# A change to a kernel

A Trainium2 kernel in Tile for eight cores. Each change is traced through the code before it is run; then its result is given, and at the end why.

## The inputs

From the reference program:

~~~python
kernel_name = 'mk_cond_seq_d2_seqx_r8_b96f96'
~~~

The reference program's inputs, by name, type and shape, before any split over the cores:

~~~text
x: bfloat16 [2, 512, 144]
cond_1152: bfloat16 [2, 144]
L0_cond_ln1_w: bfloat16 [144]
L0_cond_ln1_b: bfloat16 [144]
L0_cond_wq: bfloat16 [144, 144]
L0_cond_wk: bfloat16 [144, 144]
L0_cond_wv: bfloat16 [144, 144]
L0_cond_wo: bfloat16 [144, 144]
L0_cond_wo_b: bfloat16 [144]
L0_cond_ln2_w: bfloat16 [144]
L0_cond_ln2_b: bfloat16 [144]
L0_cond_fc1_w: bfloat16 [144, 576]
L0_cond_fc1_b: bfloat16 [576]
L0_cond_fc2_w: bfloat16 [576, 144]
L0_cond_fc2_b: bfloat16 [144]
L0_cond_ada_w: bfloat16 [144, 864]
L0_cond_ada_b: bfloat16 [864]
L1_cond_w_adaln: bfloat16 [144, 864]
L1_cond_b_adaln: bfloat16 [864]
L1_cond_w_qkv: bfloat16 [144, 432]
L1_cond_b_qkv: bfloat16 [432]
L1_cond_w_proj: bfloat16 [144, 144]
L1_cond_b_proj: bfloat16 [144]
L1_cond_w_gate: bfloat16 [144, 4]
L1_cond_w1: bfloat16 [4, 144, 576]
L1_cond_b1: bfloat16 [4, 576]
L1_cond_w2: bfloat16 [4, 576, 144]
L1_cond_b2: bfloat16 [4, 144]
~~~

## The kernel

This version passes the check below.

~~~python
from concourse import mybir, bass
BF = mybir.dt.bfloat16
FP = mybir.dt.float16
F32 = mybir.dt.float32
I32 = mybir.dt.int32
ACT = mybir.ActivationFunctionType
OP = mybir.AluOpType
AX = mybir.AxisListType
ENG = mybir.EngineType
D = 144
H = 16
HD = 9
HID = 576
C2 = 72
NE = 4
LNEXP = "natural_log_exp_and_others"
PAIRS = [(g, hf) for g in range(4) for hf in range(2)]
NSUB = 32
SHIFT = 60.0
ONE2 = 0.007826805114746094
RS_LIMIT = 1.0e30
W_NORM, W_TR, W_EV, W_GL, W_LN3 = 2, 1, 2, 2, 6
W_IF = (3, 3)
W_LN = (1, 3)
def input_shard_spec():
    return {
        "x": ("core_a", None, None),
        "cond_1152": ("core_a", None),
    }
def kernel(tc, ins, outs):
    with (
        tc.tile_pool(name="cst", bufs=1) as cst,
        tc.tile_pool(name="wrk", bufs=2) as wrk,
        tc.tile_pool(name="pbuf", bufs=6) as pbuf,
        tc.tile_pool(name="pss", bufs=2, space=bass.MemoryType.PSUM) as pss,
        tc.tile_pool(name="pst", bufs=2, space=bass.MemoryType.PSUM) as pst,
        tc.tile_pool(name="psq", bufs=1, space=bass.MemoryType.PSUM) as psq,
        tc.tile_pool(name="psa", bufs=1, space=bass.MemoryType.PSUM) as psa,
    ):
        q_v = tc.nc.vector.snap(tc.nc.vector.partition_id() % 4)
        q_p = tc.nc.tensor.snap((tc.nc.tensor.partition_id() % 4) * 128)
        pa_ = tc.nc.scalar.partition_id()
        slots = [tc.nc.scalar.snap((pa_ // 4) * 4 + (pa_ + 1 + i) % 4) for i in range(3)]
        with tc.manual_schedule(engines={ENG.PE, ENG.DVE, ENG.Activation, ENG.Pool, ENG.SP}):
            body(tc, ins, outs, cst, wrk, pbuf, pss, pst, psq, psa, q_v, q_p, slots)
def body(tc, ins, outs, cst, wrk, pbuf, pss, pst, psq, psa, q_v, q_p, slots):
    nc = tc.nc
    out = outs[0]
    V, S, G, PE, SP = nc.vector, nc.scalar, nc.gpsimd, nc.tensor, nc.sync
    def T(shape, dt=FP, name=None):
        return cst.tile(shape, dt, name=name)
    def s_tile():
        return pss.tile([128, 1024], F32, name="s", tag="s")
    def st_tile(dt=F32):
        if dt == F32:
            return pst.tile([128, 512], F32, name="st", tag="st")
        return pst.tile([128, 1024], FP, name="sth", tag="st")
    def pq_tile():
        return psq.tile([128, 512], F32, name="pq", tag="pq")
    def acc_tile():
        return psa.tile([128, 512], F32, name="acc", tag="acc")
    row = lambda ap: ap.rearrange("(o n) -> o n", o=1)
    colv = lambda ap: ap.rearrange("(c p) -> p c", p=C2)
    k72 = lambda ap: ap.rearrange("(c p) n -> p c n", p=C2)
    def kr(c):
        return C2 + 1 if c == 0 else C2
    xall = T([128, 4, D], BF, name="xall")
    cT = T([C2, 2], BF, name="cT")
    ada0 = T([C2 + 1, 2, 6 * D], BF, name="ada0")
    ada1 = T([C2 + 1, 2, 6 * D], BF, name="ada1")
    wq0 = T([C2, 2, D], BF, name="wq0")
    wk0 = T([C2, 2, D], BF, name="wk0")
    wv0 = T([128, 2, D], BF, name="wv0")
    lnp = T([C2, 4, 2], BF, name="lnp")
    wo0 = T([C2 + 1, 2, D], BF, name="wo0")
    f1 = T([128, 2, HID], BF, name="f1")
    f2 = T([128, 5, D], BF, name="f2")
    wqkv = T([128, 2, 3 * D], BF, name="wqkv")
    wo1 = T([C2 + 1, 2, D], BF, name="wo1")
    wg = T([C2, 2, NE], BF, name="wg")
    w1 = T([128, 2, NE, HID], BF, name="w1")
    w2 = T([128, NE, 5, D], BF, name="w2")
    ident = T([128, 128], name="ident")
    G.memset(ident[:], 0.0)
    G.affine_select(
        out=ident[:], in_=ident[:], compare_op=OP.not_equal, fill=1.0, base=0, pattern=[[-1, 128]],
        channel_multiplier=1,
    )
    G.memset(f1[64:128].rearrange("p c n -> p (c n)").bitcast(F32), 0.0)
    G.memset(wqkv[64:128].rearrange("p c n -> p (c n)").bitcast(F32), 0.0)
    zt = T([128, 512], name="zt")
    V.memset(zt[:].bitcast(F32), 0.0)
    sl8 = T([C2, 8, 2], F32, name="sl8")
    V.memset(sl8[:], 0.0)
    V.tensor_copy(sl8[:, 6:7, 0:1], sl8[:, bass.ds(q_v, 1), 1:2])
    V.memset(wv0[64:128].rearrange("p c n -> p (c n)").bitcast(F32), 0.0)
    adw0 = k72(ins["L0_cond_ada_w"][:, :])
    SP.dma_start(out=xall[:], in_=ins["x"][0].rearrange("(p q) d -> p q d", q=4))
    S.dma_start(out=cT[:], in_=colv(ins["cond_1152"][0]))
    SP.dma_start(out=ada0[0:C2, :, 0 : 2 * D], in_=adw0[:, :, 0 : 2 * D])
    S.preload_act_table_set(LNEXP)
    SP.dma_start(out=lnp[:, 0, :], in_=colv(ins["L0_cond_ln1_w"][:]))
    SP.dma_start(out=ada0[C2 : C2 + 1, 0, :], in_=row(ins["L0_cond_ada_b"][:]))
    SP.dma_start(out=lnp[:, 1, :], in_=colv(ins["L0_cond_ln1_b"][:]))
    SP.dma_start(out=ada0[0:C2, :, 2 * D :], in_=adw0[:, :, 2 * D :])
    SP.dma_start(out=wk0[:], in_=k72(ins["L0_cond_wk"][:, :]))
    SP.dma_start(out=wq0[:], in_=k72(ins["L0_cond_wq"][:, :]))
    SP.dma_start(out=wv0[0:C2], in_=k72(ins["L0_cond_wv"][:, :]))
    SP.dma_start(out=lnp[:, 2, :], in_=colv(ins["L0_cond_ln2_w"][:]))
    SP.dma_start(out=lnp[:, 3, :], in_=colv(ins["L0_cond_ln2_b"][:]))
    SP.dma_start(out=wo0[0:C2], in_=k72(ins["L0_cond_wo"][:, :]))
    SP.dma_start(out=wo0[C2 : C2 + 1, 0, :], in_=row(ins["L0_cond_wo_b"][:]))
    SP.dma_start(out=f1[0:C2], in_=k72(ins["L0_cond_fc1_w"][:, :]))
    SP.dma_start(out=f1[C2 : C2 + 1, 0, :], in_=row(ins["L0_cond_fc1_b"][:]))
    SP.dma_start(out=f2[:, 0:4, :], in_=ins["L0_cond_fc2_w"][0:512, :].rearrange("(k p) n -> p k n", p=128))
    SP.dma_start(out=f2[0:64, 4, :], in_=ins["L0_cond_fc2_w"][512:576, :])
    SP.dma_start(out=f2[64:65, 4, :], in_=row(ins["L0_cond_fc2_b"][:]))
    SP.dma_start(out=ada1[0:C2], in_=k72(ins["L1_cond_w_adaln"][:, :]))
    SP.dma_start(out=ada1[C2 : C2 + 1, 0, :], in_=row(ins["L1_cond_b_adaln"][:]))
    SP.dma_start(out=wqkv[0:C2], in_=k72(ins["L1_cond_w_qkv"][:, :]))
    SP.dma_start(out=wqkv[C2 : C2 + 1, 0, :], in_=row(ins["L1_cond_b_qkv"][:]))
    SP.dma_start(out=wo1[0:C2], in_=k72(ins["L1_cond_w_proj"][:, :]))
    SP.dma_start(out=wo1[C2 : C2 + 1, 0, :], in_=row(ins["L1_cond_b_proj"][:]))
    SP.dma_start(out=wg[:], in_=k72(ins["L1_cond_w_gate"][:, :]))
    for e in range(NE):
        SP.dma_start(
            out=w2[:, e, 0:4, :], in_=ins["L1_cond_w2"][e, 0:512, :].rearrange("(k p) n -> p k n", p=128)
        )
    SP.dma_start(out=w2[0:64, :, 4, :], in_=ins["L1_cond_w2"][:, 512:576, :].rearrange("e p n -> p e n"))
    SP.dma_start(out=w2[64:65, :, 4, :], in_=ins["L1_cond_b2"][:, :].rearrange("(o e) n -> o e n", o=1))
    ident_one = T([128, 1], name="ident_one")
    V.memset(ident_one[:], 1.0)
    sc = T([C2 + 1, 2], name="sc")
    V.memset(sc[64 : C2 + 1, :], 1.0)
    hmask = T([128, 4, NSUB], name="hmask")
    G.memset(hmask[:], 1.0 / 3.0)
    G.affine_select(
        out=hmask[:], in_=hmask[:], compare_op=OP.is_ge, fill=0.0, base=0, pattern=[[-32, 4], [0, NSUB]],
        channel_multiplier=1,
    )
    G.affine_select(
        out=hmask[:], in_=hmask[:], compare_op=OP.is_ge, fill=0.0, base=HD - 1, pattern=[[32, 4], [0, NSUB]],
        channel_multiplier=-1,
    )
    bmask = T([128, 4], name="bmask")
    G.memset(bmask[:], 1.0)
    G.affine_select(
        out=bmask[:], in_=bmask[:], compare_op=OP.is_ge, fill=0.0, base=0, pattern=[[-32, 4]], channel_multiplier=1
    )
    G.affine_select(
        out=bmask[:], in_=bmask[:], compare_op=OP.is_ge, fill=0.0, base=31, pattern=[[32, 4]], channel_multiplier=-1
    )
    wkp = [T([128, 2, H, 32], BF, name="wkp%d" % l) for l in range(2)]
    wqp = [T([128, 2, H, 32], BF, name="wqp%d" % l) for l in range(2)]
    sB = T([C2 + 1, 2, 128], name="sB")
    eps = T([128, 2], F32, name="eps")
    V.memset(eps[:, 0:1], 1e-5)
    V.memset(eps[:, 1:2], 1e-6)
    z32 = lambda t: t[:].rearrange("p c h d -> p (c h d)").bitcast(F32)
    V.memset(z32(wkp[0]), 0.0)
    V.memset(wkp[0][64 : C2 + 1, 0, :, HD], 3.0)
    V.memset(wkp[0][64 : C2 + 1, 0, :, HD + 1], -3.0 * SHIFT)
    V.memset(wkp[0][64:C2, 0, :, HD : HD + 2], 0.0)
    G.memset(z32(wqp[0]), 0.0)
    G.memset(wqp[0][64 : C2 + 1, 0, :, HD + 1], 1.0)
    G.memset(wqp[0][64:C2, 0, :, HD + 1], 0.0)
    hT0 = T([128, 2, 512], name="hT0")
    def hpad(eng, t, c1=True):
        f32 = lambda ap: ap.bitcast(F32)
        eng.memset(f32(t[64:128, :, :].rearrange("p c n -> p (c n)")), 0.0)
        if c1:
            eng.memset(t[64 : C2 + 1, 0, :], 1.0)
    Ms = [T([128, 4, 4, 32], name="M%d" % l) for l in range(2)]
    for m_ in Ms:
        G.memset(m_[:].rearrange("p a b c -> p (a b c)").bitcast(F32), 0.0)
    xh = T([128, 4, D], name="xh")
    xown = T([128, 1, D], F32, name="xown")
    for i in range(3):
        S.copy(sl8[:, 7:8, 0:1], sl8[:, bass.ds(slots[i], 1), 1:2])
    mv = T([128, 4, 2], F32, name="mv0")
    rs0 = T([128, 4], F32, name="rs0")
    sts6 = T([128, 4, 6], F32, name="sts6")
    cc_ = T([C2, 2], F32, name="cc_")
    se = T([C2, 2], F32, name="se")
    V.tensor_scalar(out=cc_[:], in0=cT[:], scalar1=-80.0, scalar2=None, op0=OP.max)
    S.activation(se[:], cc_[:], ACT.Exp, scale=-1.0)
    for c in range(2):
        S.copy(hT0[64:128, c, :], zt[64:128, :])
    V.bn_stats(sts6[:, 0, :], xall[:, 0, :])
    V.bn_stats(sts6[:, 1, :], xall[:, 1, :])
    V.tensor_scalar(out=se[:], in0=se[:], scalar1=1.0, scalar2=None, op0=OP.add)
    V.bn_stats(sts6[:, 2, :], xall[:, 2, :])
    V.reciprocal(se[:], se[:])
    V.bn_stats(sts6[:, 3, :], xall[:, 3, :])
    V.tensor_tensor(out=sc[0:C2, :], in0=se[:], in1=cT[:], op=OP.mult)
    for j in range(4):
        V.bn_aggr(mv[:, j, :], sts6[:, j, :])
    V.memset(hT0[64 : C2 + 1, 0, :].bitcast(F32), ONE2)
    def rstd(dst, var, n, e):
        t = wrk.tile([128, 4], F32, name="lnv")
        S.activation(t[:, 0:n], var, ACT.Ln, bias=eps[:, e : e + 1])
        S.activation(dst, t[:, 0:n], ACT.Exp, scale=-0.5)
    rstd(rs0[:], mv[:, :, 1], 4, 0)
    def mod_cols(ada, idx, p, o):
        for i in idx:
            for cc in range(2):
                for kc in range(2):
                    k = kr(kc)
                    PE.matmul(
                        p[0:C2, o : o + 1], ada[0:k, kc, i * D + cc * C2 : i * D + (cc + 1) * C2], sc[0:k, kc : kc + 1],
                        start=(kc == 0), stop=(kc == 1),
                    )
                o += 1
    g_sb = [T([128, 2, D], F32, name="g%d" % l) for l in range(2)]
    A0 = T([C2, 2, 2], F32, name="A0")
    B0 = T([C2, 2, 2], F32, name="B0")
    def affine0(l, p, part=2):
        if part != 1:
            V.scalar_tensor_tensor(out=A0[:, l, :], in0=p[0:C2, 2:4], scalar=1.0, in1=lnp[:, 2 * l, :], op0=OP.add, op1=OP.mult)
            V.scalar_tensor_tensor(out=B0[:, l, :], in0=p[0:C2, 2:4], scalar=1.0, in1=lnp[:, 2 * l + 1, :], op0=OP.add, op1=OP.mult)
        if part != 0:
            V.tensor_tensor(out=B0[:, l, :], in0=p[0:C2, 0:2], in1=B0[:, l, :], op=OP.add)
    acc = acc_tile()
    wt = [acc]
    def warm(n, cols=512):
        for _ in range(n):
            PE.matmul(
                wt[0][:, 512 - cols : 512], zt[:, 0:128], zt[:, 0:cols], start=wt[0] is not acc, stop=True,
                skip_group_check=True,
            )
    def acc_zero(n=160):
        PE.matmul(acc[:, 0:n], zt[:, 0:128], zt[:, 0:n], start=True, stop=True, skip_group_check=True)
    acc_zero(512)
    warm(6)
    PE.matmul(
        acc[:, 384:512], zt[:, 0:128], zt[:, bass.ds(q_p, 128)], start=False, stop=True, skip_group_check=True
    )
    pm = s_tile()
    mod_cols(ada0, (0, 1), pm, 0)
    wpad = lambda w: w.rearrange("p c (h d) -> p c h d", d=HD)
    G.tensor_copy(sB[0 : C2 + 1, :, :], sc[:, :].unsqueeze(2).to_broadcast([C2 + 1, 2, 128]))
    G.tensor_copy(wkp[0][0:C2, :, :, 0:HD], wpad(wk0[:]))
    def gates(ada, l, p):
        for n, i in enumerate((2, 5)):
            for kc in range(2):
                k = kr(kc)
                PE.matmul(
                    p[:, n * D : (n + 1) * D], sB[0:k, kc, :], ada[0:k, kc, i * D : (i + 1) * D],
                    start=(kc == 0), stop=(kc == 1),
                )
    def norm0(eng, j):
        eng.tensor_scalar(
            out=xh[:, j, :], in0=xall[:, j, :], scalar1=mv[:, j, 0:1], scalar2=rs0[:, j : j + 1],
            op0=OP.subtract, op1=OP.mult,
        )
    pts = [[st_tile(FP), st_tile(FP)]]
    pts.append([
        psq.tile([128, 1024], FP, name="pqh", tag="pq"), pss.tile([128, 2048], FP, name="sh", tag="s"),
    ])
    nmr = T([128, 1], F32, name="nmr")
    V.scalar_tensor_tensor(
        out=nmr[:], in0=mv[:, 3, 0:1], scalar=-1.0, in1=rs0[:, 3:4], op0=OP.mult, op1=OP.mult
    )
    norm0(V, 0)
    affine0(0, pm, 0)
    norm0(V, 1)
    affine0(0, pm, 1)
    norm0(V, 2)
    S.activation(xh[:, 3, :], xall[:, 3, :], ACT.Identity, scale=rs0[:, 3:4], bias=nmr[:])
    G.tensor_copy(wqp[0][0:C2, :, :, 0:HD], wpad(wq0[:]))
    warm(1)
    gates(ada0, 0, acc)
    S.copy(g_sb[0][:].rearrange("p a b -> p (a b)"), acc[:, 0 : 2 * D])
    for j in range(4):
        for c in range(2):
            PE.transpose(
                pts[j // 2][c][0:C2, (j % 2) * 128 : (j % 2 + 1) * 128], xh[:, j, c * C2 : (c + 1) * C2], ident[:]
            )
    for hf in range(2):
        hs = slice(hf * 256, hf * 256 + 256)
        S.activation(hT0[0:C2, 1, hs], pts[hf][1][0:C2, 0:256], ACT.Identity, bias=B0[:, 0, 1:2], scale=A0[:, 0, 1:2])
        V.tensor_scalar(
            out=hT0[0:C2, 0, hs], in0=pts[hf][0][0:C2, 0:256], scalar1=A0[:, 0, 0:1], scalar2=B0[:, 0, 0:1],
            op0=OP.mult, op1=OP.add,
        )
    vh = T([128, 4, H, 10], name="vh")
    oT = T([C2 + 1, 2, 128], name="oT")
    h2 = T([128, 2, 128], name="h2")
    hm = T([128, 5, 128], name="hm")
    hO1 = T([128, 2, 128], name="hO1")
    lg = T([128, 8], F32, name="lg")
    hme = T([128, NE, 5, 128], name="hme")
    kT = T([128, 4, 512], name="kT")
    qT = T([128, 4, 128], name="qT")
    wo_f = [T([C2 + 1, 2, D], name="wof%d" % l) for l in range(2)]
    f2_f = T([128, 5, D], name="f2f")
    w2_f = T([128, NE, 5, D], name="w2f")
    G.memset(vh[:, :, :, HD], 1.0)
    G.memset(oT[64 : C2 + 1, 0, :], 1.0)
    h4 = T([128, 2, 128], name="h4")
    hT1 = T([128, 2, 3, 128], name="hT1")
    G.memset(w1[64:128, 0].rearrange("p e n -> p (e n)").bitcast(F32), 0.0)
    G.memset(w1[64:128, 1].rearrange("p e n -> p (e n)").bitcast(F32), 0.0)
    for c in range(2):
        SP.dma_start(
            out=w1[0:C2, c, :, :], in_=ins["L1_cond_w1"][:, c * C2 : (c + 1) * C2, :].rearrange("e p h -> p e h")
        )
    SP.dma_start(out=w1[C2 : C2 + 1, 0, :, :], in_=ins["L1_cond_b1"][:, :].rearrange("(o e) h -> o e h", o=1))
    hpad(G, h2)
    hpad(G, hO1)
    hpad(G, h4)
    G.memset(hT1[64:128].rearrange("p c i n -> p (c i n)").bitcast(F32), 0.0)
    G.memset(hm[64:65, 4, :], 1.0)
    G.memset(lg[:], -3.0e38)
    G.memset(hme[64:65, :, 4, :], 1.0)
    def fold_wo(wo, l):
        G.tensor_tensor(out=wo_f[l][:, 0, :], in0=wo[:, 0, :], in1=g_sb[l][0 : C2 + 1, 0, :], op=OP.mult)
        G.tensor_tensor(out=wo_f[l][0:C2, 1, :], in0=wo[0:C2, 1, :], in1=g_sb[l][0:C2, 0, :], op=OP.mult)
    def fold_w2(dst, src, l):
        for k in range(5):
            n = 128 if k < 4 else 65
            G.tensor_tensor(out=dst[0:n, k, :], in0=src[0:n, k, :], in1=g_sb[l][0:n, 1, :], op=OP.mult)
    accv = acc[:, 0:160].rearrange("p (h d) -> p h d", d=10)
    r_ = T([128, H], F32, name="r_")
    o_ = T([128, H, HD], name="o_")
    o2 = o_[:].rearrange("p h d -> p (h d)")
    wcol = lambda w, c, g: w[:, c, 4 * g : 4 * g + 4, :].rearrange("p h d -> p (h d)")
    third = 1.0 / 3.0
    def qmm(L, dst, g, q_rhs, first):
        for c in range(2):
            PE.matmul(
                dst, wcol(wqp[L], c, g), q_rhs(c, 128), start=(first and c == 0), stop=True, skip_group_check=True,
            )
    def kmm(L, dst, g, rhs):
        for c in range(2):
            PE.matmul(dst, wcol(wkp[L], c, g), rhs(c, 128), start=(c == 0), stop=(c == 1))
    kms = [T([128, 4, 4, NSUB], name="km%d" % l) for l in range(2)]
    def kmask(L, src, g, n):
        V.tensor_tensor(
            out=kms[L][:, g : g + n, :, :], in0=src.unsqueeze(2).to_broadcast([128, n, 4, NSUB]),
            in1=hmask[:].unsqueeze(1).to_broadcast([128, n, 4, NSUB]), op=OP.mult,
        )
    def ssub(L, dst, g):
        PE.matmul(
            dst, qT[:, g, :], kms[L][:, g, :, :].rearrange("p h k -> p (h k)"), start=True, stop=True,
        )
    def redsub(M, src, g, n):
        V.tensor_reduce(
            out=M[:, g : g + n, :, HD].rearrange("p a b -> p (a b)"), in_=src[:, 0 : n * 4 * NSUB].rearrange("p (h k) -> p h k", k=NSUB),
            axis=AX.X, op=OP.max, negate=True,
        )
    def mmm(M, dst, g):
        PE.matmul(
            dst, M[:, g, :, :].rearrange("p a b -> p (a b)"), ident[:], start=False, stop=True, skip_group_check=True,
        )
    def qdiag(dst, src, g):
        V.tensor_tensor(
            out=dst[:, g, :, :], in0=src.unsqueeze(1).to_broadcast([128, 4, 128]),
            in1=bmask[:].unsqueeze(2).to_broadcast([128, 4, 128]), op=OP.mult,
        )
    def st_mm(unit, qA):
        t = s_tile()
        for b, (g, kb) in enumerate(unit):
            PE.matmul(
                t[:, b * 512 : (b + 1) * 512], kT[:, g, kb * 128 : (kb + 1) * 128],
                qA[:, g, :, :].rearrange("p h q -> p (h q)"), start=True, stop=True,
            )
        return t
    def expu(t, n=2, split=False):
        P = pbuf.tile([128, 1024], BF, name="Pu", tag="Pu")
        if split:
            S.activation(P[:, 0:512], t[:, 0:512], ACT.Exp)
            S.activation(P[:, 512:1024], t[:, 512:1024], ACT.Exp)
        else:
            S.activation(P[:, 0 : n * 512], t[:, 0 : n * 512], ACT.Exp)
        return P
    def pv(unit, P):
        for b, (g, kb) in enumerate(unit):
            for r in range(4):
                h = 4 * g + r
                PE.matmul(
                    accv[:, h, :], P[:, b * 512 + r * 128 : b * 512 + (r + 1) * 128], vh[:, kb, h, :],
                    start=False, stop=True, skip_group_check=True,
                )
    def norm_v(c):
        hs = slice(8 * c, 8 * c + 8)
        V.reciprocal(r_[:, hs], accv[:, hs, HD])
        V.tensor_tensor(
            out=o_[:, hs, :], in0=accv[:, hs, 0:HD], in1=r_[:, hs].unsqueeze(2).to_broadcast([128, 8, HD]), op=OP.mult
        )
    def tr_c(c):
        po = st_tile(FP)
        PE.transpose(po[0:C2, 0:128], o2[:, c * C2 : (c + 1) * C2], ident[:])
        V.tensor_copy(oT[0:C2, c, :], po[0:C2, 0:128])
    def proj(L, pp, c):
        k = kr(c)
        PE.matmul(pp[:, 0:D], oT[0:k, c, :], wo_f[L][0:k, c, :], start=(c == 0), stop=(c == 1))
    x1s = [T([128, D], F32, name="x1_%d" % l) for l in range(2)]
    def resid(L, pp):
        xres = xown[:] if L == 0 else x2[:].unsqueeze(1)
        V.tensor_tensor(out=x1s[L][:].unsqueeze(1), in0=pp[:, 0:D].unsqueeze(1), in1=xres, op=OP.add)
    def tail(L, pp, mid=None):
        rm = T([128, 1], F32, name="rm%d" % L)
        ub = T([128, 1], name="ub%d" % L)
        fl = T([1, 1], I32, name="fl%d" % L)
        wt[0] = s_tile()
        proj(L, pp, 0)
        warm(W_NORM)
        norm_v(1)
        V.tensor_reduce(out=rm[:], in_=accv[:, :, HD], axis=AX.X, op=OP.max)
        po = st_tile(FP)
        PE.transpose(po[0:C2, 0:128], o2[:, C2:D], ident[:])
        V.tensor_scalar(out=ub[:], in0=rm[:], scalar1=RS_LIMIT, scalar2=None, op0=OP.is_gt)
        V.tensor_copy(oT[0:C2, 1, :], po[0:C2, 0:128])
        warm(W_TR)
        proj(L, pp, 1)
        pf_ = s_tile()
        PE.matmul(pf_[0:1, 0:1], ub[:], ident_one[:], start=True, stop=True)
        resid(L, pp)
        if mid is not None:
            mid()
        warm(W_IF[L])
        ln_stats(L, lambda: V.tensor_copy(fl[:], pf_[0:1, 0:1]))
        v = nc.values_load(fl[0:1, 0:1], engines=[ENG.PE, ENG.DVE, ENG.Activation], min_val=0, max_val=128)
        ln_rstd(L, L)
        with tc.If(v != 0):
            attention_exact(L)
            ln_stats(L)
            ln_rstd(L, L)
        wt[0] = acc
    mvb = [T([128, 2], F32, name="mvb%d" % l) for l in range(3)]
    rsb = [T([128, 1], F32, name="rsb%d" % l) for l in range(3)]
    def ln_stats(L, mid=None):
        st = wrk.tile([128, 6], F32, name="st6")
        V.bn_stats(st[:], (x1s[L] if L < 2 else x2)[:])
        if mid is not None:
            mid()
        V.bn_aggr(mvb[L][:], st[:])
    def ln_rstd(L, e):
        rstd(rsb[L][:], mvb[L][:, 1:2], 1, e)
    def ln_apply(L, dst, A, B, act, wm=0):
        x = x1s[L] if L < 2 else x2
        xb = wrk.tile([128, D], FP, name="xb")
        V.tensor_scalar(out=xb[:], in0=x[:], scalar1=mvb[L][:, 0:1], scalar2=rsb[L][:, 0:1], op0=OP.subtract, op1=OP.mult)
        warm(wm)
        p = [st_tile(FP), st_tile(FP)]
        for c in range(2):
            PE.transpose(p[c][0:C2, 0:128], xb[:, c * C2 : (c + 1) * C2], ident[:])
        for c in range(2):
            if c == 1 and act:
                S.activation(dst[0:C2, 1, :], p[1][0:C2, 0:128], ACT.Identity, bias=B[:, 1:2], scale=A[:, 1:2])
            else:
                V.tensor_scalar(
                    out=dst[0:C2, c, :], in0=p[c][0:C2, 0:128], scalar1=A[:, c : c + 1], scalar2=B[:, c : c + 1],
                    op0=OP.mult, op1=OP.add,
                )
    def attention_exact(L):
        Mx = T([128, 4, 4, 32], name="Mx%d" % L)
        qm = T([128, 4, 4, 128], name="qm%d" % L)
        qx = T([128, 4, 4, 128], name="qx%d" % L)
        V.memset(Mx[:].rearrange("p a b c -> p (a b c)").bitcast(F32), 0.0)
        acc_zero()
        for g in range(4):
            qdiag(qm, qT[:, g, :], g)
            for hf in range(2):
                s = s_tile()
                for i in range(2):
                    PE.matmul(
                        s[:, i * 512 : (i + 1) * 512], qm[0:128, g, 2 * hf + i, :], kT[:, g, :], start=True, stop=True
                    )
                V.tensor_reduce(
                    out=Mx[:, g, 2 * hf : 2 * hf + 2, HD], in_=s[:].rearrange("p (a b) -> p a b", a=2),
                    axis=AX.X, op=OP.max, negate=True,
                )
            pq = st_tile()
            PE.matmul(
                pq[:, 0:128], Mx[:, g, :, :].rearrange("p a b -> p (a b)"), ident[:], start=True, stop=True,
            )
            qdiag(qx, pq[:, 0:128], g)
            V.tensor_tensor(out=qx[:, g, :, :], in0=qx[:, g, :, :], in1=qm[:, g, :, :], op=OP.add)
            for i in range(2):
                unit = ((g, 2 * i), (g, 2 * i + 1))
                pv(unit, expu(st_mm(unit, qx)))
        pp = st_tile()
        for c in range(2):
            norm_v(c)
            tr_c(c)
            proj(L, pp, c)
        resid(L, pp)
    every = T([C2 + 1, 8, 256], name="every")
    groups = [list(range(8))]
    A1 = T([C2, 2, 2], F32, name="A1")
    B1 = T([C2, 2, 2], F32, name="B1")
    x2 = T([128, D], F32, name="x2")
    q0 = lambda c, k: hT0[0:k, c, bass.ds(q_p, 128)]
    q1 = lambda c, k: hO1[0:k, c, :]
    with tc.collective(replica_groups=groups, shared_outs=[every[:]], sems=1) as cc:
        (recv,) = cc.sems
        M = Ms[0]
        h0 = lambda lo, hi: lambda c, k: hT0[0:k, c, lo:hi]
        qA = T([128, 4, 4, 128], name="qA0")
        ks = st_tile()
        for g in range(4):
            kmm(0, ks[:, g * NSUB : (g + 1) * NSUB], g, h0(0, NSUB))
        ksv = ks[:, 0 : 4 * NSUB].rearrange("p (g k) -> p g k", g=4)
        kmask(0, ksv[:, 0:1], 0, 1)
        kmask(0, ksv[:, 1:4], 1, 3)
        ka = s_tile()
        pq = pq_tile()
        q0c = acc[:, 0:128]
        qc = lambda g: pq[:, (g - 1) * 128 : g * 128]
        kmm(0, ka[:, 0:256], 0, h0(0, 256))
        qmm(0, q0c, 0, q0, True)
        kb_ = st_tile()
        kmm(0, kb_[:, 0:256], 0, h0(256, 512))
        S.copy(qT[:, 0, :], q0c)
        S.mul(kT[:, 0, 256:512], kb_[:, 0:256], third)
        for g in (1, 2, 3):
            qmm(0, qc(g), g, q0, g == 1)
        ss = ka[:, 512 : 512 + 4 * NSUB]
        ssub(0, ss, 0)
        redsub(M, ss, 0, 1)
        V.tensor_scalar(out=kT[:, 0, 0:256], in0=ka[:, 0:256], scalar1=third, scalar2=None, op0=OP.mult)
        S.copy(qT[:, 1:4, :].rearrange("p a b -> p (a b)"), pq[:, 0:384])
        vt = s_tile()
        for j in range(4):
            for c in range(2):
                PE.matmul(
                    vt[:, j * 256 : j * 256 + D], hT0[:, c, j * 128 : (j + 1) * 128], wv0[:, c, :],
                    start=(c == 0), stop=(c == 1),
                )
        S.copy(
            vh[:, :, :, 0:HD], vt[:].rearrange("p (j n) -> p j n", j=4)[:, :, 0:D].rearrange("p j (h d) -> p j h d", d=HD)
        )
        mmm(M, q0c, 0)
        qdiag(qA, q0c, 0)
        s3 = st_tile()
        k1 = st_tile()
        kmm(0, k1[:], 1, h0(0, 512))
        S.mul(kT[:, 1, :], k1[:], third)
        for g in (1, 2, 3):
            ssub(0, s3[:, (g - 1) * 4 * NSUB : g * 4 * NSUB], g)
        redsub(M, s3, 1, 3)
        units = [((g, 2 * i), (g, 2 * i + 1)) for g in range(4) for i in range(2)]
        P = {}
        def su(u, split=False):
            P[u] = expu(st_mm(units[u], qA), len(units[u]), split)
        su(0)
        for g in (1, 2, 3):
            mmm(M, qc(g), g)
        su(1)
        qdiag(qA, qc(1), 1)
        qdiag(qA, qc(2), 2)
        kmm(0, acc[:, :], 2, h0(0, 512))
        V.tensor_scalar(out=kT[:, 2, :], in0=acc[:, :], scalar1=third, scalar2=None, op0=OP.mult)
        su(2)
        k3 = st_tile()
        kmm(0, k3[:], 3, h0(0, 512))
        qdiag(qA, qc(3), 3)
        V.tensor_scalar(out=kT[:, 3, :], in0=k3[:], scalar1=third, scalar2=None, op0=OP.mult)
        su(3)
        V.tensor_copy(xown[:], xall[:, bass.ds(q_v, 1), :])
        acc_zero()
        pv(units[0], P[0])
        su(4)
        pv(units[1], P[1])
        su(5)
        pv(units[2], P[2])
        pv(units[3], P[3])
        norm_v(0)
        su(6)
        pv(units[4], P[4])
        su(7, True)
        gm = st_tile()
        mod_cols(ada0, (3, 4), gm, 0)
        affine0(1, gm)
        fold_wo(wo0, 0)
        fold_w2(f2_f, f2, 0)
        tr_c(0)
        pp = st_tile()
        pv(units[5], P[5])
        pv(units[6], P[6])
        pv(units[7], P[7])
        pm3 = pq_tile()
        tail(0, pp, lambda: (gates(ada1, 1, pm3), mod_cols(ada1, (0, 1, 3, 4), pm3, 2 * D)))
        S.preload_act_table(ACT.Gelu)
        ln_apply(0, h2, A0[:, 1, :], B0[:, 1, :], False, W_LN[0])
        warm(W_EV)
        for l in range(2):
            o = 2 * D + 4 * l
            V.tensor_scalar(out=A1[:, l, :], in0=pm3[0:C2, o + 2 : o + 4], scalar1=1.0, scalar2=None, op0=OP.add)
            V.tensor_copy(B1[:, l, :], pm3[0:C2, o : o + 2])
        V.tensor_copy(g_sb[1][:].rearrange("p a b -> p (a b)"), pm3[:, 0 : 2 * D])
        pf1 = [s_tile(), s_tile(), st_tile()]
        for k in range(5):
            n = 128 if k < 4 else 64
            o = (k % 2) * 128
            for c in range(2):
                PE.matmul(
                    pf1[k // 2][0:n, o : o + 128], f1[:, c, k * 128 : k * 128 + n], h2[:, c, :],
                    start=(c == 0), stop=(c == 1),
                )
        for a in range(2):
            S.activation(hm[:, 2 * a : 2 * a + 2, :].rearrange("p a b -> p (a b)"), pf1[a][:, 0:256], ACT.Gelu)
        S.activation(hm[0:64, 4, :], pf1[2][0:64, 0:128], ACT.Gelu)
        S.preload_act_table_set(LNEXP)
        warm(W_GL)
        pf = st_tile()
        for k in range(5):
            kk = 128 if k < 4 else 65
            PE.matmul(pf[:, 0:D], hm[0:kk, k, :], f2_f[0:kk, k, :], start=(k == 0), stop=(k == 4))
        V.tensor_tensor(out=x2[:], in0=pf[:, 0:D], in1=x1s[0][:], op=OP.add)
        ln_stats(2)
        ln_rstd(2, 1)
        ln_apply(2, hO1, A1[:, 0, :], B1[:, 0, :], True, W_LN3)
        warm(W_EV)
        for w, off, isk in ((wkp[1], D, True), (wqp[1], 0, False)):
            G.memset(z32(w), 0.0)
            if isk:
                G.memset(w[64 : C2 + 1, 0, :, HD], 3.0)
                G.memset(w[64 : C2 + 1, 0, :, HD + 1], -3.0 * SHIFT)
            else:
                G.memset(w[64 : C2 + 1, 0, :, HD + 1], 1.0)
            src = wqkv[:, :, off : off + D].rearrange("p c (h d) -> p c h d", d=HD)
            G.memset(w[64:C2, 0, :, HD : HD + 2], 0.0)
            G.tensor_copy(w[0 : C2 + 1, 0, :, 0:HD], src[0 : C2 + 1, 0])
            G.tensor_copy(w[0:C2, 1, :, 0:HD], src[0:C2, 1])
        cc.remote_dma_broadcast_einops(
            every[:], hO1[0 : C2 + 1].rearrange("p c n -> p (c n)"), remote_sem=recv, repeat="R p f -> S p R f"
        )
        cc.wait_inc(recv, 16, acquire=[every[:]])
    fin = T([128, 8, D], BF, name="fin")
    with tc.collective(replica_groups=groups, shared_outs=[fin[:]], sems=1) as cc:
        (recv,) = cc.sems
        M = Ms[1]
        wv = wqkv[:, :, 2 * D :]
        qA = T([128, 4, 4, 128], name="qA1")
        vmm = lambda dst, lhs: [
            PE.matmul(dst, lhs(c, 128), wv[:, c, :], start=(c == 0), stop=(c == 1)) for c in range(2)
        ]
        pq = pq_tile()
        qs = (pq, acc)
        qc = lambda g: qs[g // 2][:, (g % 2) * 128 : (g % 2 + 1) * 128]
        kos = [st_tile(), st_tile()]
        kovs = [k_[:, 0:256].rearrange("p (a b) -> p a b", a=2) for k_ in kos]
        ssts = [s_tile(), s_tile()]
        for a in range(2):
            for b in range(2):
                kmm(1, kos[a][:, b * 128 : (b + 1) * 128], 2 * a + b, q1)
            kmask(1, kovs[a][:, :, 0:NSUB], 2 * a, 2)
            for b in range(2):
                qmm(1, qc(2 * a + b), 2 * a + b, q1, b == 0)
            S.copy(qT[:, 2 * a : 2 * a + 2, :].rearrange("p a b -> p (a b)"), qs[a][:, 0:256])
        for a in range(2):
            S.mul(kT[:, 2 * a : 2 * a + 2, 0:128], kovs[a], third)
            for b in range(2):
                ssub(1, ssts[a][:, b * 4 * NSUB : (b + 1) * 4 * NSUB], 2 * a + b)
            redsub(M, ssts[a], 2 * a, 2)
        va = st_tile()
        vmm(va[:, 0:D], q1)
        V.tensor_copy(vh[:, 0, :, 0:HD], va[:, 0:D].rearrange("p (a d) -> p a d", d=HD))
        for g in range(4):
            mmm(M, qc(g), g)
        for i in range(3):
            S.copy(
                hT1[0 : C2 + 1, :, i, :].unsqueeze(1),
                every[:, bass.ds(slots[i], 1), :].rearrange("p o (c n) -> p o c n", c=2),
            )
        fold_wo(wo1, 1)
        for e in range(NE):
            fold_w2(w2_f[:, e], w2[:, e], 1)
        units = [
            ((0, 0),), ((1, 0),), ((0, 1), (0, 2)), ((0, 3), (2, 0)), ((1, 1), (1, 2)), ((1, 3), (3, 0)),
            ((2, 1), (2, 2)), ((2, 3), (3, 1)), ((3, 2), (3, 3)),
        ]
        oth = lambda c, k: hT1[0:k, c, :, :].rearrange("p i n -> p (i n)")
        P = {}
        def kother(g):
            k_ = st_tile()
            kmm(1, k_[:, 0:384], g, oth)
            V.tensor_scalar(out=kT[:, g, 128:512], in0=k_[:, 0:384], scalar1=third, scalar2=None, op0=OP.mult)
        qdiag(qA, qc(0), 0)
        qdiag(qA, qc(1), 1)
        kother(0)
        su(0)
        su(1)
        qdiag(qA, qc(2), 2)
        kother(1)
        qdiag(qA, qc(3), 3)
        su(2)
        su(3)
        vb = st_tile()
        for i in range(3):
            vmm(vb[:, i * D : (i + 1) * D], lambda c, k: hT1[0:k, c, i, :])
        V.tensor_copy(
            vh[:, 1:4, :, 0:HD].rearrange("p a h d -> p (a h) d"), vb[:, 0 : 3 * D].rearrange("p (a d) -> p a d", d=HD)
        )
        acc_zero()
        pv(units[0], P[0])
        pv(units[1], P[1])
        su(4)
        kother(2)
        su(5)
        pv(units[2], P[2])
        kother(3)
        pv(units[3], P[3])
        su(6)
        pv(units[4], P[4])
        pv(units[5], P[5])
        norm_v(0)
        su(7)
        su(8, True)
        pv(units[6], P[6])
        tr_c(0)
        pp = st_tile()
        pv(units[7], P[7])
        pv(units[8], P[8])
        tail(1, pp)
        S.preload_act_table(ACT.Gelu_apprx_tanh)
        ln_apply(1, h4, A1[:, 1, :], B1[:, 1, :], False, W_LN[1])
        warm(W_EV)
        m8 = T([128, 8], F32, name="m8")
        nb = T([128, 1], F32, name="nb")
        tg = T([128, NE], F32, name="tg")
        cw = T([128, NE], F32, name="cw")
        w1f = w1[:].rearrange("p c e h -> p c (e h)")
        main = [s_tile()]
        def fc1(e):
            for k in range(4):
                for c in range(2):
                    PE.matmul(
                        main[e][:, k * 128 : (k + 1) * 128], w1f[:, c, e * HID + k * 128 : e * HID + (k + 1) * 128],
                        h4[:, c, :], start=(c == 0), stop=(c == 1),
                    )
        def act1(e):
            S.activation(hme[:, e, 0:4, :].rearrange("p a b -> p (a b)"), main[e][:, 0:512], ACT.Gelu_apprx_tanh)
        fc1(0)
        act1(0)
        tl = st_tile()
        for e in range(NE):
            for c in range(2):
                PE.matmul(
                    tl[0:64, e * 128 : (e + 1) * 128], w1f[:, c, e * HID + 512 : (e + 1) * HID], h4[:, c, :],
                    start=(c == 0), stop=(c == 1),
                )
        S.activation(hme[0:64, :, 4, :], tl[0:64, :].rearrange("p (e n) -> p e n", e=NE), ACT.Gelu_apprx_tanh)
        pg = pq_tile()
        for c in range(2):
            PE.matmul(pg[:, 0:NE], h4[0:C2, c, :], wg[:, c, :], start=(c == 0), stop=(c == 1))
        V.tensor_copy(lg[:, 0:NE], pg[:, 0:NE])
        V.max(out=m8[:], in_=lg[:])
        V.tensor_scalar(out=nb[:], in0=m8[:, 0:1], scalar1=m8[:, 1:2], scalar2=-0.5, op0=OP.add, op1=OP.mult)
        main.append(s_tile())
        fc1(1)
        act1(1)
        S.activation(tg[:], lg[:, 0:NE], ACT.Tanh, bias=nb[:, 0:1])
        V.tensor_scalar(out=tg[:], in0=tg[:], scalar1=0.5, scalar2=0.5, op0=OP.mult, op1=OP.add)
        V.scalar_tensor_tensor(
            out=cw[:], in0=lg[:, 0:NE], scalar=m8[:, 1:2], in1=tg[:], op0=OP.is_ge, op1=OP.mult
        )
        main.append(st_tile())
        fc1(2)
        act1(2)
        main.append(pq_tile())
        fc1(3)
        act1(3)
        y = x1s[1]
        for e in range(NE):
            pb = s_tile() if e % 2 else st_tile()
            for k in range(5):
                kk = 128 if k < 4 else 65
                PE.matmul(pb[:, 0:D], hme[0:kk, e, k, :], w2_f[0:kk, e, k, :], start=(k == 0), stop=(k == 4))
            ny = T([128, D], F32 if e < 3 else BF, name="y_%d" % e)
            V.scalar_tensor_tensor(
                out=ny[:], in0=pb[:, 0:D], scalar=cw[:, e : e + 1], in1=y[:], op0=OP.mult, op1=OP.add
            )
            y = ny
        cc.remote_dma_broadcast_einops(fin[:], y[:], remote_sem=recv, repeat="R p f -> S p R f")
        cc.wait_inc(recv, 16, acquire=[fin[:]])
        for b in range(2):
            (SP if b == 0 else S).dma_start(
                out=out[b].rearrange("(p q) d -> p q d", q=4), in_=fin[:, 4 * b : 4 * b + 4, :]
            )
~~~

## The check

Each version is built for the chip and then run in the instruction-level simulator with its race detector on. The run must end, and the outputs must be finite and agree with the reference within bounds. A version can fail by a data race, a semaphore race, a deadlock, NaN or inf, wrong values, a read of memory that it has not written, or a refusal by the build. The simulator fills memory that was never written with NaN and refuses most reads of bytes that still belong to an earlier tile. Tile gives a tile its slot at its first write; tiles of one tag take their slots in the order in which the code first writes them, while other ready work may be reordered; a deadlock over slots is found when the kernel is built.

## Change 1, to the kernel above

~~~diff
--- before.py
+++ after.py
@@ -291,6 +291,7 @@
     lg = T([128, 8], F32, name="lg")
     hme = T([128, NE, 5, 128], name="hme")
     kT = T([128, 4, 512], name="kT")
+    qM = T([128, 4, 128], name="qM")
     qT = T([128, 4, 128], name="qT")
     wo_f = [T([C2 + 1, 2, D], name="wof%d" % l) for l in range(2)]
     f2_f = T([128, 5, D], name="f2f")
@@ -358,9 +359,17 @@
             out=dst[:, g, :, :], in0=src.unsqueeze(1).to_broadcast([128, 4, 128]),
             in1=bmask[:].unsqueeze(2).to_broadcast([128, 4, 128]), op=OP.mult,
         )
-    def st_mm(unit, qA):
+    def st_mm(unit, qA, qM=None, rows=()):
         t = s_tile()
         for b, (g, kb) in enumerate(unit):
+            if (g, kb) in rows:
+                for r in range(4):
+                    rs = slice(32 * r, 32 * r + 32)
+                    PE.matmul(
+                        t[:, b * 512 + r * 128 : b * 512 + (r + 1) * 128], kT[rs, g, kb * 128 : (kb + 1) * 128],
+                        qM[rs, g, :], start=True, stop=True,
+                    )
+                continue
             PE.matmul(
                 t[:, b * 512 : (b + 1) * 512], kT[:, g, kb * 128 : (kb + 1) * 128],
                 qA[:, g, :, :].rearrange("p h q -> p (h q)"), start=True, stop=True,
@@ -533,7 +542,7 @@
             vh[:, :, :, 0:HD], vt[:].rearrange("p (j n) -> p j n", j=4)[:, :, 0:D].rearrange("p j (h d) -> p j h d", d=HD)
         )
         mmm(M, q0c, 0)
-        qdiag(qA, q0c, 0)
+        V.tensor_copy(qM[:, 0, :], q0c)
         s3 = st_tile()
         k1 = st_tile()
         kmm(0, k1[:], 1, h0(0, 512))
@@ -542,9 +551,10 @@
             ssub(0, s3[:, (g - 1) * 4 * NSUB : g * 4 * NSUB], g)
         redsub(M, s3, 1, 3)
         units = [((g, 2 * i), (g, 2 * i + 1)) for g in range(4) for i in range(2)]
+        rows = [(0, kb) for kb in range(4)]
         P = {}
         def su(u, split=False):
-            P[u] = expu(st_mm(units[u], qA), len(units[u]), split)
+            P[u] = expu(st_mm(units[u], qA, qM, rows), len(units[u]), split)
         su(0)
         for g in (1, 2, 3):
             mmm(M, qc(g), g)
@@ -639,82 +649,98 @@
             PE.matmul(dst, lhs(c, 128), wv[:, c, :], start=(c == 0), stop=(c == 1)) for c in range(2)
         ]
         pq = pq_tile()
-        qs = (pq, acc)
-        qc = lambda g: qs[g // 2][:, (g % 2) * 128 : (g % 2 + 1) * 128]
-        kos = [st_tile(), st_tile()]
-        kovs = [k_[:, 0:256].rearrange("p (a b) -> p a b", a=2) for k_ in kos]
-        ssts = [s_tile(), s_tile()]
-        for a in range(2):
-            for b in range(2):
-                kmm(1, kos[a][:, b * 128 : (b + 1) * 128], 2 * a + b, q1)
-            kmask(1, kovs[a][:, :, 0:NSUB], 2 * a, 2)
-            for b in range(2):
-                qmm(1, qc(2 * a + b), 2 * a + b, q1, b == 0)
-            S.copy(qT[:, 2 * a : 2 * a + 2, :].rearrange("p a b -> p (a b)"), qs[a][:, 0:256])
-        for a in range(2):
-            S.mul(kT[:, 2 * a : 2 * a + 2, 0:128], kovs[a], third)
-            for b in range(2):
-                ssub(1, ssts[a][:, b * 4 * NSUB : (b + 1) * 4 * NSUB], 2 * a + b)
-            redsub(M, ssts[a], 2 * a, 2)
-        va = st_tile()
-        vmm(va[:, 0:D], q1)
-        V.tensor_copy(vh[:, 0, :, 0:HD], va[:, 0:D].rearrange("p (a d) -> p a d", d=HD))
-        for g in range(4):
-            mmm(M, qc(g), g)
+        qc = lambda g: pq[:, 0:128] if g == 0 else acc[:, (g - 1) * 128 : g * 128]
+        kA = st_tile()
+        kB = st_tile()
+        kB3 = kB[:, 0:384].rearrange("p (a b) -> p a b", a=3)
+        kmm(1, kA[:, 0:128], 0, q1)
+        qmm(1, qc(0), 0, q1, True)
+        for g in (1, 2, 3):
+            kmm(1, kB3[:, g - 1, :], g, q1)
+        kmask(1, kA[:, 0:NSUB].unsqueeze(1), 0, 1)
+        kmask(1, kB3[:, :, 0:NSUB], 1, 3)
+        for g in (1, 2, 3):
+            qmm(1, qc(g), g, q1, g == 1)
+        S.copy(qT[:, 0, :], qc(0))
+        S.mul(kT[:, 0, 0:128], kA[:, 0:128], third)
+        S.copy(qT[:, 1:4, :].rearrange("p a b -> p (a b)"), acc[:, 0:384])
+        S.mul(kT[:, 1:4, 0:128], kB3, third)
         for i in range(3):
             S.copy(
                 hT1[0 : C2 + 1, :, i, :].unsqueeze(1),
                 every[:, bass.ds(slots[i], 1), :].rearrange("p o (c n) -> p o c n", c=2),
             )
+        ss0 = s_tile()
+        ssub(1, ss0[:, 0 : 4 * NSUB], 0)
+        redsub(M, ss0, 0, 1)
+        mmm(M, qc(0), 0)
+        ss1 = s_tile()
+        ssub(1, ss1[:, 0 : 4 * NSUB], 1)
+        V.tensor_copy(qM[:, 0, :], qc(0))
+        redsub(M, ss1, 1, 1)
+        ss2 = st_tile()
+        for g in (2, 3):
+            ssub(1, ss2[:, (g - 2) * 4 * NSUB : (g - 1) * 4 * NSUB], g)
+        redsub(M, ss2, 2, 2)
+        va = st_tile()
+        vmm(va[:, 0:D], q1)
         fold_wo(wo1, 1)
         for e in range(NE):
             fold_w2(w2_f[:, e], w2[:, e], 1)
         units = [
-            ((0, 0),), ((1, 0),), ((0, 1), (0, 2)), ((0, 3), (2, 0)), ((1, 1), (1, 2)), ((1, 3), (3, 0)),
+            ((0, 0),), ((1, 0),), ((2, 0),), ((3, 0),), ((0, 1), (0, 2)), ((0, 3), (1, 1)), ((1, 2), (1, 3)),
             ((2, 1), (2, 2)), ((2, 3), (3, 1)), ((3, 2), (3, 3)),
         ]
+        rows = [(g, 0) for g in range(4)] + [(0, kb) for kb in range(1, 4)]
         oth = lambda c, k: hT1[0:k, c, :, :].rearrange("p i n -> p (i n)")
         P = {}
         def kother(g):
             k_ = st_tile()
             kmm(1, k_[:, 0:384], g, oth)
             V.tensor_scalar(out=kT[:, g, 128:512], in0=k_[:, 0:384], scalar1=third, scalar2=None, op0=OP.mult)
-        qdiag(qA, qc(0), 0)
-        qdiag(qA, qc(1), 1)
+        su(0)
+        mmm(M, qc(1), 1)
+        V.tensor_copy(qM[:, 1, :], qc(1))
+        for g in (2, 3):
+            mmm(M, qc(g), g)
+        V.tensor_copy(qM[:, 2:4, :].rearrange("p a b -> p (a b)"), acc[:, 128:384])
+        V.tensor_copy(vh[:, 0, :, 0:HD], va[:, 0:D].rearrange("p (a d) -> p a d", d=HD))
+        su(1)
         kother(0)
-        su(0)
-        su(1)
-        qdiag(qA, qc(2), 2)
-        kother(1)
-        qdiag(qA, qc(3), 3)
         su(2)
         su(3)
+        qdiag(qA, qM[:, 1, :], 1)
+        kother(1)
+        su(4)
         vb = st_tile()
         for i in range(3):
             vmm(vb[:, i * D : (i + 1) * D], lambda c, k: hT1[0:k, c, i, :])
+        qdiag(qA, qM[:, 2, :], 2)
         V.tensor_copy(
             vh[:, 1:4, :, 0:HD].rearrange("p a h d -> p (a h) d"), vb[:, 0 : 3 * D].rearrange("p (a d) -> p a d", d=HD)
         )
         acc_zero()
         pv(units[0], P[0])
+        su(5)
+        kother(2)
         pv(units[1], P[1])
-        su(4)
-        kother(2)
-        su(5)
+        su(6)
+        qdiag(qA, qM[:, 3, :], 3)
+        kother(3)
         pv(units[2], P[2])
-        kother(3)
         pv(units[3], P[3])
-        su(6)
+        su(7)
         pv(units[4], P[4])
         pv(units[5], P[5])
+        pv(units[6], P[6])
         norm_v(0)
-        su(7)
-        su(8, True)
-        pv(units[6], P[6])
+        su(8)
+        su(9, True)
+        pv(units[7], P[7])
         tr_c(0)
         pp = st_tile()
-        pv(units[7], P[7])
         pv(units[8], P[8])
+        pv(units[9], P[9])
         tail(1, pp)
         S.preload_act_table(ACT.Gelu_apprx_tanh)
         ln_apply(1, h4, A1[:, 1, :], B1[:, 1, :], False, W_LN[1])
@@ -736,6 +762,9 @@
             S.activation(hme[:, e, 0:4, :].rearrange("p a b -> p (a b)"), main[e][:, 0:512], ACT.Gelu_apprx_tanh)
         fc1(0)
         act1(0)
+        pg = pq_tile()
+        for c in range(2):
+            PE.matmul(pg[:, 0:NE], h4[0:C2, c, :], wg[:, c, :], start=(c == 0), stop=(c == 1))
         tl = st_tile()
         for e in range(NE):
             for c in range(2):
@@ -744,37 +773,38 @@
                     start=(c == 0), stop=(c == 1),
                 )
         S.activation(hme[0:64, :, 4, :], tl[0:64, :].rearrange("p (e n) -> p e n", e=NE), ACT.Gelu_apprx_tanh)
-        pg = pq_tile()
-        for c in range(2):
-            PE.matmul(pg[:, 0:NE], h4[0:C2, c, :], wg[:, c, :], start=(c == 0), stop=(c == 1))
         V.tensor_copy(lg[:, 0:NE], pg[:, 0:NE])
         V.max(out=m8[:], in_=lg[:])
         V.tensor_scalar(out=nb[:], in0=m8[:, 0:1], scalar1=m8[:, 1:2], scalar2=-0.5, op0=OP.add, op1=OP.mult)
-        main.append(s_tile())
-        fc1(1)
-        act1(1)
         S.activation(tg[:], lg[:, 0:NE], ACT.Tanh, bias=nb[:, 0:1])
         V.tensor_scalar(out=tg[:], in0=tg[:], scalar1=0.5, scalar2=0.5, op0=OP.mult, op1=OP.add)
         V.scalar_tensor_tensor(
             out=cw[:], in0=lg[:, 0:NE], scalar=m8[:, 1:2], in1=tg[:], op0=OP.is_ge, op1=OP.mult
         )
-        main.append(st_tile())
-        fc1(2)
-        act1(2)
-        main.append(pq_tile())
-        fc1(3)
-        act1(3)
-        y = x1s[1]
-        for e in range(NE):
+        ys = [x1s[1]]
+        def fc2(e):
             pb = s_tile() if e % 2 else st_tile()
             for k in range(5):
                 kk = 128 if k < 4 else 65
                 PE.matmul(pb[:, 0:D], hme[0:kk, e, k, :], w2_f[0:kk, e, k, :], start=(k == 0), stop=(k == 4))
             ny = T([128, D], F32 if e < 3 else BF, name="y_%d" % e)
             V.scalar_tensor_tensor(
-                out=ny[:], in0=pb[:, 0:D], scalar=cw[:, e : e + 1], in1=y[:], op0=OP.mult, op1=OP.add
+                out=ny[:], in0=pb[:, 0:D], scalar=cw[:, e : e + 1], in1=ys[-1][:], op0=OP.mult, op1=OP.add
             )
-            y = ny
+            ys.append(ny)
+        main.append(s_tile())
+        fc1(1)
+        act1(1)
+        main.append(st_tile())
+        fc1(2)
+        act1(2)
+        fc2(0)
+        main.append(pq_tile())
+        fc1(3)
+        act1(3)
+        for e in range(1, 4):
+            fc2(e)
+        y = ys[-1]
         cc.remote_dma_broadcast_einops(fin[:], y[:], remote_sem=recv, repeat="R p f -> S p R f")
         cc.wait_inc(recv, 16, acquire=[fin[:]])
         for b in range(2):
~~~

### Trace

1. Hunks, in order.
 - A new SBUF tile `qM` [128, 4, 128] FP.
 - `st_mm` gains `rows`: listed (g, kb) pairs become four matmuls with 32-partition operands, writing `t[:, b*512 + r*128 ...]`, tag "s".
 - Layer 0: `qdiag(qA, q0c, 0)` becomes a copy to `qM[:, 0, :]`; `rows` is group 0.
 - Layer 1: q goes to pq (g 0) and acc (g 1 to 3); k goes to `kA`, `kB`; new `ss0`, `ss1`, `ss2`; ten units instead of nine.
 - The gate matmul `pg` moves up; fc2 becomes a function and fc2(0) runs before fc1(3).

2. Values in the row form. Does slicing give the block-diagonal product? `qdiag` multiplies q by `bmask`, which is 1 where partition p lies in 32r..32r+31. The full matmul for head r thus sums only those 32 partitions, and the new one sums `kT[rs, ...]` with `qM[rs, g, :]`. Contraction 32, output 128 x 128. `kT` rows are complete, since `kmm` writes all 128 output columns of the padded weights. The arithmetic is the same.

3. Operands of the row form. `rs` starts at 0, 32, 64 and 96, equal for both operands. The Trainium skill's TensorE page names those starts as the row tile positions. FP in SBUF, fp32 out in PSUM, 128 columns: legal.

4. Banks of the row form. `t` is [128, 1024] F32, 4096 bytes, two banks. For layer 0 su(0), unit ((0,0),(0,1)), b = 0: r = 0 writes columns 0..127, r = 1 128..255, r = 2 256..383, r = 3 384..511. That is bytes 0..2047, all one bank, on all 128 partitions. For b = 1 the four write columns 512..1023, all in the second bank. So four different row tiles write one bank in all four quadrants, back to back.

5. Does anything order those four writes? They are consecutive on the PE queue with no other engine between them. The weights differ in row group, so LDWEIGHTS of the next can be pulled ahead and the matmuls run concurrently; the TensorE page gives a start offset of about 4 ns for such row tiles. Completion in program order does not keep them from overlapping: at N = 128 each streams for over 50 ns. The PSUM page of the Trainium skill states that different row tiles may not access the same bank at the same time, that software must synchronise them, and that two such writes in one bank x quadrant raise the collision at 4 or more fp32 columns. Here there are 128 columns.

6. Could Tile insert the wait? Its handling of same-bank pairs covers two different engines; two TensorE instructions get queue order only, with row tiles named as the exception needing their own PSUM tile. The printed loop uses one tile `t`, and no manual dependency stands there. Could the earlier kernel already contain this? Its contractions are 128, 73, 72 and 65 rows, all above 64 and starting at partition 0, so each spans the whole row extent. The 32-row form is new. The suspicion stands.

7. has_written in that bank: each of the four has `start=True`, clearing bits over the bank, but nothing accumulates into t afterwards. No loss of values there.

8. Layer 0 writers. `V.tensor_copy(qM[:, 0, :], q0c)` follows `mmm(M, q0c, 0)`. The `rows` list has (0,0)..(0,3), so su(0) and su(1) never read `qA[:, 0]`. Units from su(2) read g 1 to 3, written by the remaining `qdiag`s. `kT[:, 0]` is written in both halves before su(0).

9. Layer 1 accumulation in acc. `qmm(1, qc(g), g, q1, g == 1)`: g = 1, c = 0 clears the bank; g = 2 and 3 write columns 128..383 with bits clear, so their first matmul overwrites and the second adds. `mmm` adds with start False. No start falls in acc until `acc_zero()`, which follows the copies to `qM[:, 1]` and `qM[:, 2:4]`. g = 0 in pq starts its own bank. Those sums hold.

10. kB columns: groups 1 to 3 at 0, 128 and 256 of `kB`; each completes its two-matmul group before the next starts. Complete groups keep their data when bits clear.

11. Layer 1 reads. su(0)..su(3) read `qM[:, g]` and `kT[:, g, 0:128]`; the copies and `S.mul`s come earlier. su(4), ((0,1),(0,2)), follows kother(0). su(5), ((0,3),(1,1)), follows `qdiag` 1 and kother(1). su(7) follows `qdiag` 2 and kother(2); su(8) and su(9) follow `qdiag` 3 and kother(3). `vh[:, 0]` is copied before pv(units[0]), and `vh[:, 1:4]` before pv(units[4]). The 16 (g, kb) pairs in `units` each occur once, and pv runs 0 to 9.

12. Slots. "st" (2): kA, kB, ss2 after kA's two readers, va after kB's, kother(0) after `redsub` of ss2, kother(1) after va's copy. "s" (2): ss0, ss1, then su(0) after `redsub` of ss0. "Pu" (6): su(0)..su(5) take six; su(6) needs P[0], whose pv comes before it; su(9) needs P[3], read before it. No cycle.

13. Tail. `pg` takes pq after the layer's q reads; `lg` copies it before `main[3]` takes pq. fc2(0) reads `hme[:, 0]`, whose act1(0) and `tl` activation came earlier; its `pb` takes tl's slot after that read. `cw` is written before fc2(0). `ys` chains x1, y_0, y_1, y_2, y_3, as before.

14. Space: `qM` adds 1024 bytes a partition, a small growth.

15. Weighing. The dataflow, slots and accumulations close, so values would agree if the writes did not collide. The one fault is step 5: in every listed unit, first met at layer 0's su(0), four row tiles write one PSUM bank with nothing separating them. It occurs on every schedule, since the four are adjacent on the PE queue. The remaining doubt is whether the simulator flags row-tile overlaps within one engine. The forecast is a PSUM bank conflict reported as a data race.

Verdict before the run: it fails with a data race (chance of passing: 22 in 100).

### Result

The version failed with a data race.

~~~text
concourse.bass_interp.WorkerRaceCondition: Worker process crashed during simulation: 1 (exit code 1), 2 (exit code 1), 3 (exit code 1), 4 (exit code 1), 5 (exit code 1), 6 (exit code 1), 7 (exit code 1), 8 (exit code 1)
Worker 1 raised bass_rust.PsumBankConflict: PSUM bank conflict (core 0): PE WRITE(s_408) and the earlier PE WRITE(s_408) both use PSUM bank 0, partitions 0-31, and nothing orders them: the earlier instruction is PE instruction #130 and engine PE is only synchronized with PE instructions through #118. PSUM collision: two Tensor Engine matmuls from different row tiles (stationary operands at SBUF partitions 0 and 32, tiling mode 32x128) write the same PSUM bank quadrant (partitions 0-127 and 0-127) without ordering. The PE array runs different row tiles of one tiling mode concurrently; on trn2 t [cut]
Prior Instruction I-409 :  PE Matmult wait:S[DVE_88]>=39 out=[dt.float32@s_408_set:[[1024, 128], [1, 128]]] in=[dt.float16@qM_310_set:[[512, 32], [1, 128]], dt.float16@kT_309_set:[[2048, 32], [1, 128]]] start_tensor_calc=True stop_tensor_calc=True tile_size=(32, 128) tile_position=(0, 0) ldweights=False  layer=timed_kernel
Current Instruction I-410 :  PE Matmult out=[dt.float32@s_408_set+128:[[1024, 128], [1, 128]]] in=[dt.float16@qM_310_set+16384:[[512, 32], [1, 128]], dt.float16@kT_309_set+65536:[[2048, 32], [1, 128]]] start_tensor_calc=True stop_tensor_calc=True tile_size=(32, 128) tile_position=(32, 0) ldweights=False  layer=timed_kernel
Prior Instruction Traceback:
File "kernel.py", line 45, in kernel
body(tc, ins, outs, cst, wrk, pbuf, pss, pst, psq, psa, q_v, q_p, slots)
File "kernel.py", line 558, in body
su(0)
File "kernel.py", line 557, in su
P[u] = expu(st_mm(units[u], qA, qM, rows), len(units[u]), split)
~~~

## Trying a fix

Steps 4 and 5 found it. Instructions I-409 and I-410 are `su(0)`'s matmuls for r = 0 and r = 1, positions (0, 0) and (32, 0), both in bank 0 of s_408; PE is synchronized only through #118, short of #130. A cross-engine wait between row tiles is one cure.

~~~diff
--- before.py
+++ after.py
@@ -360,5 +360,5 @@
             in1=bmask[:].unsqueeze(2).to_broadcast([128, 4, 128]), op=OP.mult,
         )
-    def st_mm(unit, qA, qM=None, rows=()):
+    def st_mm(unit, qA, qM=None, rows=(), Pr=None):
         t = s_tile()
         for b, (g, kb) in enumerate(unit):
@@ -370,4 +370,6 @@
                         qM[rs, g, :], start=True, stop=True,
                     )
+                    cs = slice(b * 512 + r * 128, b * 512 + (r + 1) * 128)
+                    S.activation(Pr[:, cs], t[:, cs], ACT.Exp)
                 continue
             PE.matmul(
@@ -375,4 +377,6 @@
                 qA[:, g, :, :].rearrange("p h q -> p (h q)"), start=True, stop=True,
             )
+            if Pr is not None:
+                S.activation(Pr[:, b * 512 : (b + 1) * 512], t[:, b * 512 : (b + 1) * 512], ACT.Exp)
         return t
     def expu(t, n=2, split=False):
@@ -555,5 +559,9 @@
         P = {}
         def su(u, split=False):
-            P[u] = expu(st_mm(units[u], qA, qM, rows), len(units[u]), split)
+            if any(p in rows for p in units[u]):
+                P[u] = pbuf.tile([128, 1024], BF, name="Pu", tag="Pu")
+                st_mm(units[u], qA, qM, rows, P[u])
+            else:
+                P[u] = expu(st_mm(units[u], qA), len(units[u]), split)
         su(0)
         for g in (1, 2, 3):
~~~

Each head's exponential now reads the bank before the next row tile writes it. Tile serializes two engines on one bank, so that write waits for the read, which waited for the earlier matmul. Both layers share `su`, so every row unit is covered. No tile or bank is added, and `Pu` still rotates six slots. The risk is a later fault in layer 1's reordering, which the first crash hid; its reads and accumulations close on recount. Chance of passing: 86 in 100.

The patched version passed the check.

The run confirms the patch and, with it, layer 1's row units; the patched version was not run on a chip. It cures the fault: in a block, each row tile's write waits for ScalarE's read of the previous one in the same bank. The wait through another engine is one cure and not the only one: row tiles that write different PSUM banks need no such wait. Given up are the overlap of row tiles within a block and the single exponential over each row unit, also for (1,1) in the mixed unit. The row form and `qM` stay. No other place needs mending.

## Why change 1 failed

The deciding rule is in the Trainium skill's PSUM page: different row tiles may not write one bank quadrant at the same time, and software must synchronise them. The message shows the rule applied to writes at disjoint columns that stood in order on the PE queue.

In the first kernel each bank of `t` got one matmul over `kT[:, g, ...]`, all 128 rows, with `qdiag` supplying the masked q; that was the protection.

A run on the chip would go wrong too: the page reports error 1004 measured on trn2.

The trace in hindsight. The forecast before the first run was right. Step 5 decided it, resting on the bank arithmetic of step 4. The result settles the doubt left in step 15: the simulator does flag row-tile overlap within PE. It also confirms step 6, that queue order brought no wait. Layer 1's closures in steps 9 to 13, the slots apart, were not reached in the failing run, since all eight workers stopped; the traceback printed, worker 1's, points to layer 0. The patched version, which keeps layer 1's reordering, passed, so those closures bore out and no second fault was hidden.

To carry over. When a full-height matmul is split into matmuls on different 32-partition row groups, check whether their outputs share a PSUM bank and quadrant: disjoint columns and PE queue order do not keep row tiles apart.
